# First raw-Bass version of the bidirectional selective-scan block with a routed expert FFN gate: row-pipelined over five engines, with hand-written semaphores

A Trainium2 kernel in raw Bass, reviewed for correctness before it was run.

## The reference

~~~python
import numpy as np
import jax
import jax.numpy as jnp
def _softmax(x, axis=-1):
    return jax.nn.softmax(x, axis=axis)
def _gelu(x):
    return jax.nn.gelu(x, approximate=True)
def _silu(x):
    return jax.nn.silu(x)
def _sigmoid(x):
    return jax.nn.sigmoid(x)
def _layernorm(x, axis=-1, eps=1e-05):
    m = jnp.mean(x, axis=axis, keepdims=True)
    v = jnp.var(x, axis=axis, keepdims=True)
    return (x - m) / jnp.sqrt(v + eps)
def _scatter_add(tgt, idx, src, axis=0):
    return tgt.at[idx].add(src)
def _segment_sum(src, seg, n):
    return jax.ops.segment_sum(src, seg, n)
kernel_name = 'mk_recurrent_d1_jaxref_r4_5c5fb3'
def setup_inputs(seed: int=0):
    np.random.seed(seed)
    _w = jnp.asarray
    def _L0_attn_setup():
        import jax, jax.numpy as jnp
        import numpy as np
        D_INNER, D_STATE, DT_RANK = (256, 16, 32)
        def _selective_scan(x, x_proj_w, dt_proj_w, dt_proj_b, A_log, Dp):
            A = -jnp.exp(A_log)
            dbc = jnp.einsum('bld,nd->bln', x, x_proj_w)
            delta, Bm, Cm = jnp.split(dbc, [DT_RANK, DT_RANK + D_STATE], axis=-1)
            delta = jax.nn.softplus(jnp.einsum('blr,dr->bld', delta, dt_proj_w) + dt_proj_b)
            deltaA = jnp.exp(delta[..., None] * A)
            BX = delta[..., None] * Bm[:, :, None, :] * x[..., None]
            def comb(e1, e2):
                a1, b1 = e1
                a2, b2 = e2
                return (a2 * a1, a2 * b1 + b2)
            _, hs = jax.lax.associative_scan(comb, (deltaA, BX), axis=1)
            y = jnp.einsum('blds,bls->bld', hs, Cm)
            return y + Dp * x
        key = jax.random.key(seed)
        ks = jax.random.split(key, 12)
        B, L = (4, 512)
        A_row = jnp.log(jnp.arange(1, D_STATE + 1, dtype=jnp.float32))
        A_log = jnp.tile(A_row[None, :], (D_INNER, 1))
        s = 0.02
        return {'x': jax.random.normal(ks[0], (B, L, D_INNER), jnp.float32), 'x_proj_w': jax.random.normal(ks[1], (DT_RANK + 2 * D_STATE, D_INNER), jnp.float32) * s, 'dt_proj_w': jax.random.normal(ks[2], (D_INNER, DT_RANK), jnp.float32) * DT_RANK ** (-0.5), 'dt_proj_b': jax.random.normal(ks[3], (D_INNER,), jnp.float32) * 0.1 - 4.0, 'A_log': A_log, 'D': jnp.ones((D_INNER,), jnp.float32), 'x_proj_b_w': jax.random.normal(ks[4], (DT_RANK + 2 * D_STATE, D_INNER), jnp.float32) * s, 'dt_proj_b_w': jax.random.normal(ks[5], (D_INNER, DT_RANK), jnp.float32) * DT_RANK ** (-0.5), 'dt_proj_b_b': jax.random.normal(ks[6], (D_INNER,), jnp.float32) * 0.1 - 4.0, 'A_b_log': A_log, 'D_b': jnp.ones((D_INNER,), jnp.float32)}
    _L0_attn_in = _L0_attn_setup()
    def _L0_ffn_setup():
        import jax, jax.numpy as jnp
        import numpy as np
        B, S, H = (8, 1024, 256)
        NAV = 128
        E = 8
        F = 2 * H
        key = jax.random.key(seed)
        ks = jax.random.split(key, 12)
        def w(k, shape, fan_in):
            return jax.random.normal(k, shape, dtype=jnp.float32) / np.sqrt(fan_in)
        return {'hidden_states': jax.random.normal(ks[0], (B, S, H), dtype=jnp.float32), 'Wp1': w(ks[1], (H, NAV), H), 'bp1': jnp.zeros((NAV,), jnp.float32), 'Wp2': w(ks[2], (NAV, E), NAV), 'bp2': jnp.zeros((E,), jnp.float32), 'W1': w(ks[3], (E, H, F), H), 'b1': jnp.zeros((E, F), jnp.float32), 'W2': w(ks[4], (E, F, H), F), 'b2': jnp.zeros((E, H), jnp.float32), 'Wo': w(ks[5], (H, H), H), 'bo': jnp.zeros((H,), jnp.float32)}
    _L0_ffn_in = _L0_ffn_setup()
    _d = {'L0_attn_x': _L0_attn_in['x'], 'L0_attn_x_proj_w': _L0_attn_in['x_proj_w'], 'L0_attn_dt_proj_w': _L0_attn_in['dt_proj_w'], 'L0_attn_dt_proj_b': _L0_attn_in['dt_proj_b'], 'L0_attn_A_log': _L0_attn_in['A_log'], 'L0_attn_D': _L0_attn_in['D'], 'L0_attn_x_proj_b_w': _L0_attn_in['x_proj_b_w'], 'L0_attn_dt_proj_b_w': _L0_attn_in['dt_proj_b_w'], 'L0_attn_dt_proj_b_b': _L0_attn_in['dt_proj_b_b'], 'L0_attn_A_b_log': _L0_attn_in['A_b_log'], 'L0_attn_D_b': _L0_attn_in['D_b'], 'L0_ffn_Wp1': _L0_ffn_in['Wp1'], 'L0_ffn_bp1': _L0_ffn_in['bp1'], 'L0_ffn_Wp2': _L0_ffn_in['Wp2'], 'L0_ffn_bp2': _L0_ffn_in['bp2'], 'L0_ffn_W1': _L0_ffn_in['W1'], 'L0_ffn_b1': _L0_ffn_in['b1'], 'L0_ffn_W2': _L0_ffn_in['W2'], 'L0_ffn_b2': _L0_ffn_in['b2'], 'L0_ffn_Wo': _L0_ffn_in['Wo'], 'L0_ffn_bo': _L0_ffn_in['bo']}
    _x0 = _d['L0_attn_x']
    _d['L0_attn_x'] = jax.random.normal(jax.random.fold_in(jax.random.key(seed), 1), (32, 512, 256), dtype=_x0.dtype)
    del _x0
    return _d
def reference(L0_attn_x, L0_attn_x_proj_w, L0_attn_dt_proj_w, L0_attn_dt_proj_b, L0_attn_A_log, L0_attn_D, L0_attn_x_proj_b_w, L0_attn_dt_proj_b_w, L0_attn_dt_proj_b_b, L0_attn_A_b_log, L0_attn_D_b, L0_ffn_Wp1, L0_ffn_bp1, L0_ffn_Wp2, L0_ffn_bp2, L0_ffn_W1, L0_ffn_b1, L0_ffn_W2, L0_ffn_b2, L0_ffn_Wo, L0_ffn_bo):
    def _L0_attn_ref(x, x_proj_w, dt_proj_w, dt_proj_b, A_log, D, x_proj_b_w, dt_proj_b_w, dt_proj_b_b, A_b_log, D_b):
        import jax, jax.numpy as jnp
        import numpy as np
        D_INNER, D_STATE, DT_RANK = (256, 16, 32)
        def _selective_scan(x, x_proj_w, dt_proj_w, dt_proj_b, A_log, Dp):
            A = -jnp.exp(A_log)
            dbc = jnp.einsum('bld,nd->bln', x, x_proj_w)
            delta, Bm, Cm = jnp.split(dbc, [DT_RANK, DT_RANK + D_STATE], axis=-1)
            delta = jax.nn.softplus(jnp.einsum('blr,dr->bld', delta, dt_proj_w) + dt_proj_b)
            deltaA = jnp.exp(delta[..., None] * A)
            BX = delta[..., None] * Bm[:, :, None, :] * x[..., None]
            def comb(e1, e2):
                a1, b1 = e1
                a2, b2 = e2
                return (a2 * a1, a2 * b1 + b2)
            _, hs = jax.lax.associative_scan(comb, (deltaA, BX), axis=1)
            y = jnp.einsum('blds,bls->bld', hs, Cm)
            return y + Dp * x
        y = _selective_scan(x, x_proj_w, dt_proj_w, dt_proj_b, A_log, D)
        xb = x[:, ::-1]
        yb = _selective_scan(xb, x_proj_b_w, dt_proj_b_w, dt_proj_b_b, A_b_log, D_b)
        return y + yb[:, ::-1]
    def _L0_ffn_ref(hidden_states, Wp1, bp1, Wp2, bp2, W1, b1, W2, b2, Wo, bo):
        import jax, jax.numpy as jnp
        import numpy as np
        B, S, H = (8, 1024, 256)
        NAV = 128
        E = 8
        F = 2 * H
        last = hidden_states[:, -1, :]
        logits = jax.nn.gelu(last @ Wp1 + bp1, approximate=False) @ Wp2 + bp2
        action_probs = jax.nn.softmax(logits, axis=-1)
        sel = jnp.argmax(action_probs, axis=-1)
        w1 = W1[sel]
        w2 = W2[sel]
        h = jax.nn.gelu(jnp.einsum('bsh,bhf->bsf', hidden_states, w1) + b1[sel][:, None, :], approximate=False)
        reasoned = jnp.einsum('bsf,bfh->bsh', h, w2) + b2[sel][:, None, :]
        out = reasoned @ Wo + bo
        return hidden_states + 0.3 * out
    x = L0_attn_x
    xn = _layernorm(x, axis=-1)
    s = _L0_attn_ref(xn, L0_attn_x_proj_w, L0_attn_dt_proj_w, L0_attn_dt_proj_b, L0_attn_A_log, L0_attn_D, L0_attn_x_proj_b_w, L0_attn_dt_proj_b_w, L0_attn_dt_proj_b_b, L0_attn_A_b_log, L0_attn_D_b)
    g = _silu(_L0_ffn_ref(xn, L0_ffn_Wp1, L0_ffn_bp1, L0_ffn_Wp2, L0_ffn_bp2, L0_ffn_W1, L0_ffn_b1, L0_ffn_W2, L0_ffn_b2, L0_ffn_Wo, L0_ffn_bo))
    x = x + s * g
    return x
_drawn_inputs = setup_inputs
def setup_inputs(seed=0):
    import zlib
    import numpy as np
    out = dict(_drawn_inputs(seed))
    spreads = {'L0_attn_D': (1.0, 0.2),
     'L0_attn_D_b': (1.0, 0.2),
     'L0_ffn_bp1': (0.0, 0.1),
     'L0_ffn_bp2': (0.0, 0.1),
     'L0_ffn_b1': (0.0, 0.774),
     'L0_ffn_b2': (0.0, 0.505),
     'L0_ffn_bo': (0.0, 0.496)}
    factors = {'L0_attn_x_proj_w': 8.0,
     'L0_attn_dt_proj_w': 8.0,
     'L0_attn_dt_proj_b': 8.0,
     'L0_attn_A_log': 8.0,
     'L0_attn_x_proj_b_w': 8.0,
     'L0_attn_dt_proj_b_w': 8.0,
     'L0_attn_dt_proj_b_b': 8.0,
     'L0_attn_A_b_log': 8.0}
    for name, (base, spread) in spreads.items():
        noise = np.random.default_rng([zlib.crc32(name.encode()), seed]).standard_normal(out[name].shape)
        drawn = base * np.exp(spread * noise) if base else spread * noise
        out[name] = jnp.asarray(drawn.astype(out[name].dtype))
    for name, factor in factors.items():
        out[name] = (out[name] * factor).astype(out[name].dtype)
    return out
~~~

## The kernel

A first version; none has passed the check yet.

The kernel normalises each batch row, runs a forward and a backward selective scan over 16 states each, evaluates the expert chosen by a router, and stores `x + s * silu(ffn)`. While row `row` goes through its 32 scan steps, the projections, softplus and FFN of `row + 1` run in the gaps through one shared PSUM bank, `pf`. B and C are broadcast over partitions by bf16 selector matmuls on a three-way split. The states are summed on the PE into `yps`, and the finished sums are copied out and transposed back to tokens during the first steps of the next row.

~~~python
import concourse.bass as bass
from concourse import mybir
from contextlib import ExitStack
def mamba_moe_block(nc, x, xw_f, dtw_f, dtb_f, alog_f, d_f, xw_b, dtw_b, dtb_b, alog_b, d_b,
                    wp1, bp1, wp2, bp2, w1, b1, w2, b2, wo, bo, out):
    f32, bf16, u32 = mybir.dt.float32, mybir.dt.bfloat16, mybir.dt.uint32
    ALU, ACT = mybir.AluOpType, mybir.ActivationFunctionType
    NB, T, D = x.shape
    P = 128
    DT = D // P
    C = T // P
    N = alog_f.shape[1]
    R = dtw_f.shape[1]
    NE, _, F = w1.shape
    FT = F // P
    H = P // 2
    STEPS = 2 * N
    UNITS = 17
    RING = 4
    AHEAD = 3
    EPS = 1e-5
    RESET = 3e38
    LEAST_RATE = 1e-36
    ctx = ExitStack()
    with ctx:
        def sb(name, shape, dt=f32):
            return ctx.enter_context(nc.sbuf_tensor(name, shape, dt))
        def pb(name):
            return ctx.enter_context(nc.psum_tensor(name, [P, T], f32))
        def sem(name):
            return ctx.enter_context(nc.semaphore(name))
        ident = sb("ident", [P, P])
        ident2 = sb("ident2", [P, H])
        sel3a = sb("sel3a", [96, 32])
        sel3 = sb("sel3", [96, 32])
        selector = sb("selector", [96, 32, P], bf16)
        ones_row = sb("ones_row", [1, P])
        eps = sb("eps", [P, 1])
        xw_raw = sb("xw_raw", [P, D])
        dtw_raw = sb("dtw_raw", [P, DT, 2 * R])
        wx_delta = sb("wx_delta", [P, DT, 2 * R])
        wx_bc = sb("wx_bc", [P, 2, DT, 96])
        dtw = sb("dtw", [2 * R, DT, P])
        dtb = sb("dtb", [P, 2, DT])
        alog = sb("alog", [P, 2, DT, N])
        rate = sb("rate", [P, 2, DT, N])
        dskip = sb("dskip", [P, 2, DT])
        dsum = sb("dsum", [P, DT])
        diag_d = sb("diag_d", [P, DT, H])
        wo_sb = sb("wo_sb", [P, DT, D])
        bo_row = sb("bo_row", [1, D])
        xl = sb("xl", [NB, D])
        xl_stats = sb("xl_stats", [NB, 6])
        xl_mv = sb("xl_mv", [NB, 2])
        xl_ln = sb("xl_ln", [NB, 1])
        xl_rs = sb("xl_rs", [NB, 1])
        xl_shift = sb("xl_shift", [NB, 1])
        xnl = sb("xnl", [NB, D])
        xlT = sb("xlT", [P, DT, NB])
        wp1_sb = sb("wp1_sb", [P, DT, P])
        bp1_sb = sb("bp1_sb", [P, 1])
        wp2_sb = sb("wp2_sb", [P, NE])
        bp2_row = sb("bp2_row", [1, NE])
        hA = sb("hA", [P, NB])
        lmax = sb("lmax", [NB, 8])
        lneg = sb("lneg", [NB, 1])
        lexp = sb("lexp", [NB, NE])
        lsum = sb("lsum", [NB, 1])
        lrec = sb("lrec", [NB, 1])
        probs = sb("probs", [NB, NE])
        pmax = sb("pmax", [NB, 8])
        pidx = sb("pidx", [NB, 8], u32)
        expert_row = sb("expert_row", [1, NB], u32)
        xin = sb("xin", [P, C, D])
        stats = sb("stats", [P, C, 6])
        mv = sb("mv", [P, C, 2])
        lnv = sb("lnv", [P, C])
        rs = sb("rs", [P, C])
        shift = sb("shift", [P, C])
        xn = sb("xn", [P, C, D])
        xnT = sb("xnT", [P, DT, T])
        dpr = sb("dpr", [2 * R, T])
        bc3 = sb("bc3", [96, 2, 2, T], bf16)
        rest = sb("rest", [96, 2, T])
        mid = sb("mid", [96, 2, T], bf16)
        ex = sb("ex", [P, 2, DT, T])
        relu = sb("relu", [P, 2, DT, T])
        one_ex = sb("one_ex", [P, 2, DT, T])
        lg = sb("lg", [P, 2, DT, T])
        delta = sb("delta", [P, 2, 2, DT, T])
        dx = sb("dx", [P, 2, 2, DT, T])
        w1_sb = sb("w1_sb", [P, DT, F])
        w2_sb = sb("w2_sb", [P, FT, D])
        b1_sb = sb("b1_sb", [P, FT])
        b2_sb = sb("b2_sb", [P, DT])
        hT = sb("hT", [P, FT, T])
        rT = sb("rT", [P, DT, T])
        zz = sb("zz", [P, C, D])
        gate = sb("gate", [P, 2, C, D])
        b_sb = sb("b_sb", [P, RING, T])
        bx = sb("bx", [P, RING, DT, T])
        hs = sb("hs", [P, 2, DT, T])
        hc = sb("hc", [P, RING, DT, T])
        ysb = sb("ysb", [P, 2, T])
        xres = sb("xres", [P, C, D])
        og = sb("og", [P, C, D])
        decay = [pb("decay0"), pb("decay1")]
        cps = [pb("c0"), pb("c1")]
        bps = pb("b0")
        yps = [pb("y0"), pb("y1")]
        pf = pb("front_bank")
        s_wload, s_rload = sem("weights_loaded"), sem("router_loaded")
        s_ident0, s_ident, s_const, s_sel = (sem(n) for n in ("ident0", "ident_ready", "const_ready", "sel_ready"))
        s_wT, s_wev, s_aexp, s_rate = (sem(n) for n in ("wT_ready", "wT_copied", "a_exp", "rate_ready"))
        s_rv, s_ra, s_rp = sem("router_dve"), sem("router_act"), sem("router_pe")
        s_sel_row = sem("expert_row_ready")
        s_x, s_xr, s_w = sem("x_loaded"), sem("xres_loaded"), sem("expert_loaded")
        s_bn, s_mv, s_ln, s_rs, s_shift = (sem(n) for n in ("bn_done", "mv_done", "ln_done", "rs_done", "shift_done"))
        s_xn, s_xnT = sem("xn_done"), sem("xnT_done")
        s_pf, s_pffree = sem("front_bank_full"), sem("front_bank_free")
        s_dpr, s_hi, s_rest, s_mid, s_lo = (sem(n) for n in ("dpr_done", "hi_done", "rest_done", "mid_done", "lo_done"))
        s_abs, s_relu, s_ex, s_onex, s_lg = (sem(n) for n in ("abs_done", "relu_done", "ex_done", "onex_done", "lg_done"))
        s_corr, s_sum, s_delta, s_dx, s_reset = (sem(n) for n in ("corr_done", "sum_done", "delta_done", "dx_done", "reset_done"))
        s_gelu, s_r, s_zz, s_gate = (sem(n) for n in ("gelu_done", "r_done", "zz_done", "gate_done"))
        s_bps, s_bsb, s_bx = sem("b_psum"), sem("b_sbuf"), sem("bx_done")
        s_decay, s_scan, s_cps, s_hc, s_red = (sem(n) for n in ("decay_done", "scan_done", "c_psum", "hc_done", "sum_states_done"))
        s_yev, s_y, s_yfree = sem("y_copied"), sem("y_tokens"), sem("y_tokens_free")
        s_yg, s_out, s_store = sem("yg_done"), sem("out_done"), sem("stored")
        def wait(eng, s, value):
            if not isinstance(value, int) or value > 0:
                eng.wait_ge(s, value)
        def rows(body):
            def run(eng):
                for par in range(2):
                    body(par, par, False)
                if NB > 4:
                    with eng.Fori(1, NB // 2 - 1) as i:
                        for par in range(2):
                            body(i * 2 + par, par, False)
                for par in range(2):
                    body(NB - 2 + par, par, par == 1)
            return run
        x_rows = x.rearrange("b (p c) d -> b p (c d)", c=C)
        out_rows = out.rearrange("b (p c) d -> b p (c d)", c=C)
        w1_v = w1.rearrange("e (k p) f -> e p k f", p=P)
        w2_v = w2.rearrange("e (k p) d -> e p k d", p=P)
        b1_v = b1.rearrange("e (k p) -> e p k", p=P)
        b2_v = b2.rearrange("e (k p) -> e p k", p=P)
        def one(view, row):
            return view[row] if isinstance(row, int) else view[bass.ds(row, 1)].squeeze(0)
        block = ctx.enter_context(nc.Block())
        @block.sync
        def _(sp):
            sp.dma_start(xl[:, :], x[:, T - 1, :]).then_inc(s_rload, 16)
            sp.dma_start(wp1_sb[:, :, :], wp1.rearrange("(k p) n -> p k n", p=P)).then_inc(s_rload, 16)
            sp.dma_start(bp1_sb[:, :], bp1.rearrange("(p a) -> p a", a=1)).then_inc(s_rload, 16)
            sp.dma_start(wp2_sb[:, :], wp2).then_inc(s_rload, 16)
            sp.dma_start(bp2_row[:, :], bp2.rearrange("(a n) -> a n", a=1)).then_inc(s_rload, 16)
            sp.dma_start(xin[:, :, :], x_rows[0].rearrange("p (c d) -> p c d", c=C)).then_inc(s_x, 16)
            for g, w in enumerate((xw_f, xw_b)):
                sp.dma_start(xw_raw[64 * g:64 * g + 64, :], w).then_inc(s_wload, 16)
            for g, w in enumerate((dtw_f, dtw_b)):
                sp.dma_start(dtw_raw[:, :, R * g:R * g + R], w.rearrange("(k p) r -> p k r", p=P)).then_inc(s_wload, 16)
            for g, (bias, al, dd) in enumerate(((dtb_f, alog_f, d_f), (dtb_b, alog_b, d_b))):
                sp.dma_start(dtb[:, g, :], bias.rearrange("(k p) -> p k", p=P), allow_slow_non_contiguous=True).then_inc(s_wload, 16)
                sp.dma_start(alog[:, g, :, :], al.rearrange("(k p) n -> p k n", p=P)).then_inc(s_wload, 16)
                sp.dma_start(dskip[:, g, :], dd.rearrange("(k p) -> p k", p=P), allow_slow_non_contiguous=True).then_inc(s_wload, 16)
            sp.dma_start(wo_sb[:, :, :], wo.rearrange("(k p) n -> p k n", p=P)).then_inc(s_wload, 16)
            sp.dma_start(bo_row[:, :], bo.rearrange("(a n) -> a n", a=1)).then_inc(s_wload, 16)
            sp.wait_ge(s_rv, 10)
            sp.dma_start(expert_row[:, :], pidx[:, 0:1], allow_slow_non_contiguous=True).then_inc(s_sel_row, 16)
            sp.wait_ge(s_sel_row, 16)
            def load_expert(row):
                wait(sp, s_r, row * 2)
                sel = sp.value_load(expert_row[0:1, row:row + 1] if isinstance(row, int) else expert_row[0:1, bass.ds(row, 1)],
                                    min_val=0, max_val=NE - 1)
                sp.dma_start(w1_sb[:, :, :], one(w1_v, sel)).then_inc(s_w, 16)
                sp.dma_start(w2_sb[:, :, :], one(w2_v, sel)).then_inc(s_w, 16)
                sp.dma_start(b1_sb[:, :], one(b1_v, sel), allow_slow_non_contiguous=True).then_inc(s_w, 16)
                sp.dma_start(b2_sb[:, :], one(b2_v, sel), allow_slow_non_contiguous=True).then_inc(s_w, 16)
            def load_x(row):
                wait(sp, s_xn, row * C)
                sp.dma_start(xin[:, :, :].rearrange("p c d -> p (c d)"), one(x_rows, row)).then_inc(s_x, 16)
            def store(row):
                wait(sp, s_out, row + 1)
                sp.dma_start(one(out_rows, row), og[:, :, :].rearrange("p c d -> p (c d)")).then_inc(s_store, 16)
            def load_residual(row):
                wait(sp, s_out, row)
                sp.dma_start(xres[:, :, :].rearrange("p c d -> p (c d)"), one(x_rows, row)).then_inc(s_xr, 16)
            load_expert(0)
            def body(row, par, last):
                if not last:
                    load_x(row + 1)
                    load_expert(row + 1)
                if isinstance(row, int) and row == 0:
                    load_residual(row)
                else:
                    store(row - 1)
                    load_residual(row)
            rows(body)(sp)
            store(NB - 1)
            sp.wait_ge(s_store, 16 * NB)
        @block.gpsimd
        def _(pool):
            nc.gpsimd.memset(ident[:, :], 0.0).then_inc(s_ident0, 1)
            nc.gpsimd.memset(ones_row[:, :], 1.0).then_inc(s_const, 1)
            nc.gpsimd.memset(eps[:, :], EPS).then_inc(s_const, 1)
            pool.wait_ge(s_ident0, 1)
            nc.gpsimd.affine_select(out=ident[:, :], in_=ident[:, :], compare_op=ALU.not_equal, fill=1.0, base=0,
                                    pattern=[[-1, P]], channel_multiplier=1).then_inc(s_ident, 1)
            def low_part(row, par, g):
                pool.wait_ge(s_mid, row * 4 + 2 * g + 2)
                nc.gpsimd.tensor_tensor(bc3[64:96, par, g, :], rest[64:96, g, :], mid[64:96, g, :],
                                        ALU.subtract).then_inc(s_lo, 1)
            def times_b(row, par, s):
                g = s // N
                pool.wait_ge(s_bsb, row * STEPS + s + 1)
                if s % N == 0:
                    pool.wait_ge(s_dx, row * 2 + g + 1)
                wait(pool, s_scan, row * 2 * STEPS + 2 * (s - RING) + 2)
                nc.gpsimd.tensor_tensor(bx[:, s % RING, :, :], dx[:, par, g, :, :],
                                        b_sb[:, s % RING, :].unsqueeze(1).broadcast_to([P, DT, T]),
                                        ALU.mult).then_inc(s_bx, 1)
            for g in range(2):
                low_part(0, 0, g)
            def body(row, par, last):
                for s in range(STEPS):
                    times_b(row, par, s)
                    if not last and s in (10, 12):
                        low_part(row + 1, 1 - par, (s - 10) // 2)
            rows(body)(pool)
        @block.scalar
        def _(act):
            A = nc.scalar.activation
            act.wait_ge(s_wload, 12 * 16)
            A(rate[:, :, :, :].rearrange("p a k n -> p (a k n)"), alog[:, :, :, :].rearrange("p a k n -> p (a k n)"),
              ACT.Exp).then_inc(s_aexp, 1)
            act.wait_ge(s_const, 2)
            act.wait_ge(s_rv, 2)
            A(xl_ln[:, :], xl_mv[:, 1:2], ACT.Ln, bias=eps[0:NB, :]).then_inc(s_ra, 1)
            act.wait_ge(s_ra, 1)
            A(xl_rs[:, :], xl_ln[:, :], ACT.Exp, scale=-0.5).then_inc(s_ra, 1)
            act.wait_ge(s_rv, 3)
            A(xnl[:, :], xl[:, :], ACT.Identity, scale=xl_rs[:, :], bias=xl_shift[:, :]).then_inc(s_ra, 1)
            act.wait_ge(s_rp, 2)
            A(hA[:, :], pf[:, 256:256 + NB], ACT.Gelu, bias=bp1_sb[:, :]).then_inc(s_ra, 1)
            act.wait_ge(s_rv, 6)
            A(lexp[:, :], pf[0:NB, 384:384 + NE], ACT.Exp, bias=lneg[:, :], accum_out=lsum[:, :]).then_inc(s_ra, 1)
            def normalise_scale(row):
                act.wait_ge(s_mv, row * C + C)
                wait(act, s_shift, row)
                A(lnv[:, :], mv[:, :, 1], ACT.Ln, bias=eps[:, :]).then_inc(s_ln, 1)
                act.wait_ge(s_ln, row + 1)
                A(rs[:, :], lnv[:, :], ACT.Exp, scale=-0.5).then_inc(s_rs, 1)
            def normalise(row):
                act.wait_ge(s_shift, row + 1)
                wait(act, s_zz, row * 2)
                for c in range(C):
                    A(xn[:, c, :], xin[:, c, :], ACT.Identity, scale=rs[:, c:c + 1], bias=shift[:, c:c + 1]).then_inc(s_xn, 1)
            def copy_xnT(row, k):
                act.wait_ge(s_pf, row * UNITS + k + 1)
                if k == 0:
                    wait(act, s_red, (row - 1) * STEPS + 1)
                    wait(act, s_dx, row * 2)
                A(xnT[:, k, :].rearrange("p (q c) -> p c q", c=C), pf[:, :].rearrange("p (c q) -> p c q", c=C),
                  ACT.Copy).then_inc(s_xnT, 1)
                act.wait_ge(s_xnT, row * 2 + k + 1)
                act.sem_inc(s_pffree, 1)
            def copy_delta_low(row):
                act.wait_ge(s_pf, row * UNITS + 3)
                A(dpr[:, :], pf[0:2 * R, :], ACT.Copy).then_inc(s_pffree, 1)
            def high_part(row, par, g):
                act.wait_ge(s_pf, row * UNITS + 4 + g)
                wait(act, s_bps, (row - 1) * STEPS)
                A(bc3[:, par, g, :], pf[0:96, :], ACT.Copy).then_inc(s_hi, 1)
            def middle_part(row, par, g):
                act.wait_ge(s_rest, row * 2 + g + 1)
                A(bc3[32:64, par, g, :], rest[32:64, g, :], ACT.Copy).then_inc(s_mid, 1)
                wait(act, s_lo, row * 2 - 1 + g)
                A(mid[64:96, g, :], rest[64:96, g, :], ACT.Copy).then_inc(s_mid, 1)
            def absolute(row, q):
                g, k = q // DT, q % DT
                act.wait_ge(s_pf, row * UNITS + 6 + q)
                wait(act, s_corr, (row - 1) * 2 + g + 1)
                A(ex[:, g, k, :], pf[:, :], ACT.Abs, bias=dtb[:, g, k:k + 1]).then_inc(s_abs, 1)
                wait(act, s_delta, (row - 1) * 2 + g + 1)
                A(relu[:, g, k, :], pf[:, :], ACT.Relu, bias=dtb[:, g, k:k + 1]).then_inc(s_pffree, 1)
            def exp_abs(row, g):
                act.wait_ge(s_abs, row * 4 + 2 * g + 2)
                A(ex[:, g, :, :], ex[:, g, :, :], ACT.Exp, scale=-1.0).then_inc(s_ex, 1)
            def one_plus(row, g):
                act.wait_ge(s_ex, row * 2 + g + 1)
                wait(act, s_sum, (row - 1) * 2 + g + 1)
                A(one_ex[:, g, :, :], ex[:, g, :, :], ACT.Copy, bias=1.0).then_inc(s_onex, 1)
            def log_one_plus(row, g):
                wait(act, s_delta, (row - 1) * 2 + g + 1)
                act.wait_ge(s_onex, row * 2 + g + 1)
                A(lg[:, g, :, :], one_ex[:, g, :, :], ACT.Ln).then_inc(s_lg, 1)
            def gelu(row, j):
                act.wait_ge(s_pf, row * UNITS + 10 + j)
                act.wait_ge(s_w, row * 64 + 64)
                A(hT[:, j, :], pf[:, :], ACT.Gelu, bias=b1_sb[:, j:j + 1]).then_inc(s_pffree, 1)
            def reasoned(row, k):
                act.wait_ge(s_pf, row * UNITS + 14 + k)
                A(rT[:, k, :], pf[:, :], ACT.Identity, bias=b2_sb[:, k:k + 1]).then_inc(s_r, 1)
                act.wait_ge(s_r, row * 2 + k + 1)
                act.sem_inc(s_pffree, 1)
            def silu(row, par):
                act.wait_ge(s_zz, row * 2 + 2)
                wait(act, s_yg, (row - 1) * 2)
                A(gate[:, par, :, :], zz[:, :, :], ACT.Silu).then_inc(s_gate, 1)
            def front(row, par, s):
                if s == 1:
                    normalise_scale(row)
                if s == 2:
                    normalise(row)
                if s in (4, 5):
                    copy_xnT(row, s - 4)
                if s == 7:
                    copy_delta_low(row)
                if s in (8, 10):
                    high_part(row, par, (s - 8) // 2)
                if s in (9, 11):
                    middle_part(row, par, (s - 9) // 2)
                if s in (12, 13):
                    absolute(row, s - 12)
                if s == 14:
                    exp_abs(row, 0)
                if s == 15:
                    one_plus(row, 0)
                if s == 16:
                    log_one_plus(row, 0)
                if s in (17, 18):
                    absolute(row, s - 15)
                if s == 19:
                    exp_abs(row, 1)
                if s == 20:
                    one_plus(row, 1)
                if s == 21:
                    log_one_plus(row, 1)
                if s in (23, 24, 25, 26):
                    gelu(row, s - 23)
                if s in (28, 29):
                    reasoned(row, s - 28)
                if s == 31:
                    silu(row, par)
            def copy_b(row, s):
                act.wait_ge(s_bps, row * STEPS + s + 1)
                wait(act, s_bx, row * STEPS + s - RING + 1)
                A(b_sb[:, s % RING, :], bps[:, :], ACT.Copy).then_inc(s_bsb, 1)
            def copy_y(row):
                act.wait_ge(s_red, row * STEPS + STEPS)
                wait(act, s_y, row * 2)
                for k in range(2):
                    A(ysb[:, k, :], yps[k][:, :], ACT.Copy).then_inc(s_yev, 1)
            for s in range(STEPS):
                front(0, 0, s)
            for s in range(AHEAD - 1):
                copy_b(0, s)
            def body(row, par, last):
                for s in range(STEPS):
                    g, n = s // N, s % N
                    for k in range(DT):
                        if n == 0:
                            act.wait_ge(s_reset, row * 4 + g * 2 + 2)
                        wait(act, s_scan, row * 2 * STEPS + 2 * (s - 1) + k + 1)
                        A(decay[k][:, :], delta[:, par, g, k, :], ACT.Exp, scale=rate[:, g, k, n:n + 1]).then_inc(s_decay, 1)
                    if s + AHEAD - 1 < STEPS:
                        copy_b(row, s + AHEAD - 1)
                    elif not last:
                        copy_b(row + 1, s + AHEAD - 1 - STEPS)
                    if s == 1 and not (isinstance(row, int) and row == 0):
                        copy_y(row - 1)
                    if not last:
                        front(row + 1, 1 - par, s)
            act.wait_ge(s_rate, 1)
            rows(body)(act)
            copy_y(NB - 1)
        @block.vector
        def _(dve):
            V = nc.vector
            dve.wait_ge(s_ident, 1)
            V.tensor_tensor(ident2[:, :], ident[:, 0:H], ident[:, H:P], ALU.add).then_inc(s_sel, 1)
            V.tensor_tensor(sel3a[:, :], ident[0:96, 0:32], ident[0:96, 32:64], ALU.add).then_inc(s_sel, 1)
            dve.wait_ge(s_sel, 2)
            V.tensor_tensor(sel3[:, :], sel3a[:, :], ident[0:96, 64:96], ALU.add).then_inc(s_sel, 1)
            dve.wait_ge(s_sel, 3)
            V.tensor_copy(selector[:, :, :], sel3[:, :].unsqueeze(2).broadcast_to([96, 32, P])).then_inc(s_sel, 1)
            dve.wait_ge(s_rload, 5 * 16)
            V.bn_stats(xl_stats[:, :], xl[:, :]).then_inc(s_rv, 1)
            dve.wait_ge(s_rv, 1)
            V.bn_aggr(xl_mv[:, :], xl_stats[:, :]).then_inc(s_rv, 1)
            dve.wait_ge(s_ra, 2)
            V.scalar_tensor_tensor(xl_shift[:, :], xl_mv[:, 0:1], -1.0, xl_rs[:, :], ALU.mult, ALU.mult).then_inc(s_rv, 1)
            dve.wait_ge(s_rp, 1)
            V.tensor_copy(xlT[:, :, :], pf[:, 0:DT * NB].rearrange("p (k b) -> p k b", k=DT)).then_inc(s_rv, 1)
            dve.wait_ge(s_rp, 3)
            V.max(lmax[:, :], pf[0:NB, 384:384 + NE]).then_inc(s_rv, 1)
            dve.wait_ge(s_rv, 5)
            V.tensor_scalar(lneg[:, :], lmax[:, 0:1], -1.0, None, ALU.mult).then_inc(s_rv, 1)
            dve.wait_ge(s_ra, 5)
            V.reciprocal(lrec[:, :], lsum[:, :]).then_inc(s_rv, 1)
            dve.wait_ge(s_rv, 7)
            V.tensor_scalar(probs[:, :], lexp[:, :], lrec[:, 0:1], None, ALU.mult).then_inc(s_rv, 1)
            dve.wait_ge(s_rv, 8)
            V.max(pmax[:, :], probs[:, :]).then_inc(s_rv, 1)
            dve.wait_ge(s_rv, 9)
            V.max_index(pidx[:, :], pmax[:, :], probs[:, :]).then_inc(s_rv, 1)
            dve.wait_ge(s_wT, 1)
            wT = pf[:, 0:2 * P].rearrange("p (k g m) -> p k g m", k=DT, g=2)
            for g in range(2):
                V.tensor_copy(wx_delta[:, :, R * g:R * g + R], wT[:, :, g, 0:R]).then_inc(s_wev, 1)
                for k in range(DT):
                    V.tensor_copy(wx_bc[:, g, k, :].rearrange("p (a m) -> p a m", a=3),
                                  wT[:, k, g, R:64].unsqueeze(1).broadcast_to([P, 3, 32])).then_inc(s_wev, 1)
            V.tensor_copy(dtw[:, :, :], pf[0:2 * R, 2 * P:4 * P].rearrange("r (k m) -> r k m", k=DT)).then_inc(s_wev, 1)
            V.tensor_tensor(dsum[:, :], dskip[:, 0, :], dskip[:, 1, :], ALU.add).then_inc(s_wev, 1)
            dve.wait_ge(s_wev, 8)
            for k in range(DT):
                V.tensor_scalar(diag_d[:, k, :], ident2[:, :], dsum[:, k:k + 1], None, ALU.mult).then_inc(s_wev, 1)
            dve.wait_ge(s_aexp, 1)
            V.tensor_scalar(rate[:, :, :, :].rearrange("p a k n -> p (a k n)"), rate[:, :, :, :].rearrange("p a k n -> p (a k n)"),
                            -1.0, -LEAST_RATE, ALU.mult, ALU.min).then_inc(s_rate, 1)
            def mean_variance(row):
                dve.wait_ge(s_x, row * 16 + 16)
                wait(dve, s_shift, row)
                for c in range(C):
                    V.bn_stats(stats[:, c, :], xin[:, c, :]).then_inc(s_bn, 1)
                for c in range(C):
                    dve.wait_ge(s_bn, row * C + c + 1)
                    V.bn_aggr(mv[:, c, :], stats[:, c, :]).then_inc(s_mv, 1)
            def shift_of(row):
                dve.wait_ge(s_rs, row + 1)
                wait(dve, s_xn, row * C)
                V.scalar_tensor_tensor(shift[:, :], mv[:, :, 0], -1.0, rs[:, :], ALU.mult, ALU.mult).then_inc(s_shift, 1)
            def rest_of(row, par, g):
                dve.wait_ge(s_hi, row * 2 + g + 1)
                wait(dve, s_lo, (row - 1) * 2 + g + 1)
                V.tensor_tensor(rest[:, g, :], pf[0:96, :], bc3[:, par, g, :], ALU.subtract).then_inc(s_rest, 1)
                dve.wait_ge(s_rest, row * 2 + g + 1)
                dve.sem_inc(s_pffree, 1)
            def correction(row, g):
                dve.wait_ge(s_lg, row * 2 + g + 1)
                V.scalar_tensor_tensor(one_ex[:, g, :, :], one_ex[:, g, :, :], 1.0, ex[:, g, :, :],
                                       ALU.subtract, ALU.subtract).then_inc(s_corr, 1)
            def log1p(row, g):
                dve.wait_ge(s_corr, row * 2 + g + 1)
                V.tensor_tensor(lg[:, g, :, :], lg[:, g, :, :], one_ex[:, g, :, :], ALU.subtract).then_inc(s_sum, 1)
            def step_size(row, par, g):
                dve.wait_ge(s_sum, row * 2 + g + 1)
                dve.wait_ge(s_pffree, row * UNITS + 7 + 2 * g)
                wait(dve, s_decay, (row - 1) * 2 * STEPS)
                V.tensor_tensor(delta[:, par, g, :, :], lg[:, g, :, :], relu[:, g, :, :], ALU.add).then_inc(s_delta, 1)
            def step_x(row, par, g):
                dve.wait_ge(s_delta, row * 2 + g + 1)
                dve.wait_ge(s_xnT, row * 2 + 2)
                wait(dve, s_bx, (row - 1) * STEPS)
                V.tensor_tensor(dx[:, par, g, :, :], delta[:, par, g, :, :], xnT[:, :, :], ALU.mult).then_inc(s_dx, 1)
            def reset(row, par, g):
                dve.wait_ge(s_dx, row * 2 + g + 1)
                t0 = (T - 1) * g
                for k in range(DT):
                    V.memset(delta[:, par, g, k, t0:t0 + 1], RESET).then_inc(s_reset, 1)
            def gate_input(row, v):
                dve.wait_ge(s_pf, row * UNITS + 16 + v)
                if v == 0:
                    wait(dve, s_gate, row)
                V.scalar_tensor_tensor(zz[:, 2 * v:2 * v + 2, :], pf[:, :].rearrange("p (c d) -> p c d", c=2), 0.3,
                                       xn[:, 2 * v:2 * v + 2, :], ALU.mult, ALU.add).then_inc(s_zz, 1)
                dve.wait_ge(s_zz, row * 2 + v + 1)
                dve.sem_inc(s_pffree, 1)
            def front(row, par, s):
                if s == 0:
                    mean_variance(row)
                if s == 1:
                    shift_of(row)
                if s in (8, 10):
                    rest_of(row, par, (s - 8) // 2)
                for g, at in ((0, 16), (1, 21)):
                    if s == at + 1:
                        correction(row, g)
                    if s == at + 2:
                        log1p(row, g)
                    if s == at + 3:
                        step_size(row, par, g)
                    if s == at + 4:
                        step_x(row, par, g)
                    if s == at + 5:
                        reset(row, par, g)
                if s in (29, 30):
                    gate_input(row, s - 29)
            def output(row, par, v):
                dve.wait_ge(s_y, row * 2 + v + 1)
                dve.wait_ge(s_gate, row + 1)
                wait(dve, s_store, row * 16)
                V.tensor_tensor(og[:, 2 * v:2 * v + 2, :], yps_tok(v), gate[:, par, 2 * v:2 * v + 2, :], ALU.mult).then_inc(s_yg, 1)
                dve.wait_ge(s_yg, row * 2 + v + 1)
                dve.sem_inc(s_yfree, 1)
            def yps_tok(v):
                return pf[:, :].rearrange("p (c d) -> p c d", c=2)
            def residual(row):
                dve.wait_ge(s_yg, row * 2 + 2)
                dve.wait_ge(s_xr, row * 16 + 16)
                V.tensor_tensor(og[:, :, :], og[:, :, :], xres[:, :, :], ALU.add).then_inc(s_out, 1)
            def times_c(row, s):
                dve.wait_ge(s_scan, row * 2 * STEPS + 2 * s + 2)
                dve.wait_ge(s_cps, row * STEPS + s + 1)
                wait(dve, s_red, row * STEPS + s - RING + 1)
                V.tensor_tensor(hc[:, s % RING, :, :], hs[:, s % 2, :, :],
                                cps[s % 2][:, :].unsqueeze(1).broadcast_to([P, DT, T]), ALU.mult).then_inc(s_hc, 1)
            def scan(row, s, k):
                g = s // N
                u = slice(None) if g == 0 else slice(None, None, -1)
                dve.wait_ge(s_bx, row * STEPS + s + 1)
                dve.wait_ge(s_decay, row * 2 * STEPS + 2 * s + k + 1)
                wait(dve, s_hc, row * STEPS + s - 1)
                V.tensor_tensor_scan(hs[:, s % 2, k, u], decay[k][:, u], bx[:, s % RING, k, u], 0.0,
                                     ALU.mult, ALU.add).then_inc(s_scan, 1)
            for s in range(STEPS):
                front(0, 0, s)
            def body(row, par, last):
                for s in range(STEPS):
                    scan(row, s, 0)
                    if s:
                        times_c(row, s - 1)
                    scan(row, s, 1)
                    if not (isinstance(row, int) and row == 0):
                        if s in (3, 4):
                            output(row - 1, 1 - par, s - 3)
                        if s == 5:
                            residual(row - 1)
                    if not last:
                        front(row + 1, 1 - par, s)
                times_c(row, STEPS - 1)
            rows(body)(dve)
            for v in range(2):
                output(NB - 1, 1, v)
            residual(NB - 1)
        @block.tensor
        def _(pe):
            M = nc.tensor.matmul
            pe.wait_ge(s_ident, 1)
            pe.wait_ge(s_ra, 3)
            for k in range(DT):
                ins = nc.tensor.transpose(pf[:, k * NB:(k + 1) * NB], xnl[:, k * P:(k + 1) * P], ident[0:NB, 0:NB])
            ins.then_inc(s_rp, 1)
            pe.wait_ge(s_rv, 4)
            for k in range(DT):
                ins = M(pf[:, 256:256 + NB], wp1_sb[:, k, :], xlT[:, k, :], start=(k == 0), stop=(k == DT - 1))
            ins.then_inc(s_rp, 1)
            pe.wait_ge(s_ra, 4)
            M(pf[0:NB, 384:384 + NE], hA[:, :], wp2_sb[:, :], start=True, stop=False)
            M(pf[0:NB, 384:384 + NE], ones_row[:, 0:NB], bp2_row[:, :], start=False, stop=True).then_inc(s_rp, 1)
            pe.wait_ge(s_wload, 12 * 16)
            pe.wait_ge(s_ra, 5)
            for k in range(DT):
                nc.tensor.transpose(pf[:, k * P:(k + 1) * P], xw_raw[:, k * P:(k + 1) * P], ident[:, :])
            for k in range(DT):
                ins = nc.tensor.transpose(pf[0:2 * R, (2 + k) * P:(3 + k) * P], dtw_raw[:, k, :], ident[:, :])
            ins.then_inc(s_wT, 1)
            pe.wait_ge(s_wev, 10)
            pe.wait_ge(s_sel, 4)
            def unit(row, u):
                wait(pe, s_pffree, row * UNITS + u)
                if u == 0:
                    wait(pe, s_yfree, (row - 1) * 2)
            def transpose_xn(row, k):
                unit(row, k)
                for c in range(C):
                    pe.wait_ge(s_xn, row * C + C)
                    ins = nc.tensor.transpose(pf[:, c * P:(c + 1) * P], xn[:, c, k * P:(k + 1) * P], ident[:, :])
                ins.then_inc(s_pf, 1)
            def project_delta(row):
                unit(row, 2)
                pe.wait_ge(s_xnT, row * 2 + 2)
                for k in range(DT):
                    ins = M(pf[0:2 * R, :], wx_delta[:, k, :], xnT[:, k, :], start=(k == 0), stop=(k == DT - 1))
                ins.then_inc(s_pf, 1)
            def project_bc(row, g):
                unit(row, 3 + g)
                for k in range(DT):
                    ins = M(pf[0:96, :], wx_bc[:, g, k, :], xnT[:, k, :], start=(k == 0), stop=(k == DT - 1))
                ins.then_inc(s_pf, 1)
            def expand_delta(row, q):
                g, k = q // DT, q % DT
                unit(row, 5 + q)
                M(pf[:, :], dtw[R * g:R * g + R, k, :], dpr[R * g:R * g + R, :], start=True, stop=True).then_inc(s_pf, 1)
            def ffn_in(row, j):
                unit(row, 9 + j)
                pe.wait_ge(s_w, row * 64 + 64)
                for k in range(DT):
                    ins = M(pf[:, :], w1_sb[:, k, j * P:(j + 1) * P], xnT[:, k, :], start=(k == 0), stop=(k == DT - 1))
                ins.then_inc(s_pf, 1)
            def ffn_out(row, m):
                unit(row, 13 + m)
                for j in range(FT):
                    ins = M(pf[:, :], w2_sb[:, j, m * P:(m + 1) * P], hT[:, j, :], start=(j == 0), stop=(j == FT - 1))
                ins.then_inc(s_pf, 1)
            def ffn_final(row, v):
                unit(row, 15 + v)
                for h in range(2):
                    c, to = 2 * v + h, pf[:, h * D:(h + 1) * D]
                    for k in range(DT):
                        M(to, rT[:, k, :].rearrange("p (q c) -> p c q", c=C)[:, c, :], wo_sb[:, k, :], start=(k == 0), stop=False)
                    ins = M(to, ones_row[:, :], bo_row[:, :], start=False, stop=True)
                ins.then_inc(s_pf, 1)
            def front(row, s):
                if s in (3, 4):
                    transpose_xn(row, s - 3)
                if s == 6:
                    project_delta(row)
                if s in (7, 9):
                    project_bc(row, (s - 7) // 2)
                if s in (11, 12):
                    expand_delta(row, s - 11)
                if s in (16, 17):
                    expand_delta(row, s - 14)
                if s in (22, 23, 24, 25):
                    ffn_in(row, s - 22)
                if s in (27, 28):
                    ffn_out(row, s - 27)
                if s in (29, 30):
                    ffn_final(row, s - 29)
            def broadcast_b(row, par, s):
                wait(pe, s_bsb, row * STEPS + s)
                if s == 0:
                    pe.wait_ge(s_lo, row * 2 + 2)
                g, n = s // N, s % N
                M(bps[:, :], selector[:, n, :], bc3[:, par, g, :], start=True, stop=True).then_inc(s_bps, 1)
            def broadcast_c(row, par, s):
                wait(pe, s_hc, row * STEPS + s - 1)
                g, n = s // N, s % N
                M(cps[s % 2][:, :], selector[:, N + n, :], bc3[:, par, g, :], start=True, stop=True).then_inc(s_cps, 1)
            def skip_term(row):
                wait(pe, s_yev, row * 2)
                for k in range(DT):
                    for i in range(2):
                        M(yps[i][H * k:H * k + H, :], diag_d[H * i:H * i + H, k, :], xnT[H * i:H * i + H, k, :],
                          start=True, stop=False, skip_group_check=True)
            def add_state(row, s):
                pe.wait_ge(s_hc, row * STEPS + s + 1)
                for k in range(DT):
                    for i in range(2):
                        ins = M(yps[i][H * k:H * k + H, :], ident2[H * i:H * i + H, :], hc[H * i:H * i + H, s % RING, k, :],
                                start=False, stop=(s == STEPS - 1), skip_group_check=True)
                ins.then_inc(s_red, 1)
            def tokens_of_y(row, v):
                wait(pe, s_yfree, row * 2 + v)
                pe.wait_ge(s_pffree, (row + 2) * UNITS) if not (isinstance(row, int) and row == NB - 1) else pe.wait_ge(s_pffree, NB * UNITS)
                pe.wait_ge(s_yev, row * 2 + 2)
                for h in range(2):
                    for i in range(2):
                        to = pf[:, h * D:(h + 1) * D].rearrange("p (k a m) -> p a k m", k=DT, a=2)[:, i]
                        ins = nc.tensor.transpose(to, ysb[:, i, :].rearrange("p (q c) -> p c q", c=C)[:, 2 * v + h, :], ident[:, :])
                ins.then_inc(s_y, 1)
            for s in range(STEPS):
                front(0, s)
            for s in range(AHEAD):
                broadcast_b(0, 0, s)
            broadcast_c(0, 0, 0)
            def body(row, par, last):
                for s in range(STEPS):
                    if s == 0:
                        skip_term(row)
                    if s + 1 < STEPS:
                        broadcast_c(row, par, s + 1)
                    elif not last:
                        broadcast_c(row + 1, 1 - par, 0)
                    if s + AHEAD < STEPS:
                        broadcast_b(row, par, s + AHEAD)
                    elif not last:
                        broadcast_b(row + 1, 1 - par, s + AHEAD - STEPS)
                    if s in (1, 2) and not (isinstance(row, int) and row == 0):
                        tokens_of_y(row - 1, s - 1)
                    if not last:
                        front(row + 1, s)
                    add_state(row, s)
            rows(body)(pe)
            for v in range(2):
                tokens_of_y(NB - 1, v)
_INS = ["L0_attn_x", "L0_attn_x_proj_w", "L0_attn_dt_proj_w", "L0_attn_dt_proj_b", "L0_attn_A_log", "L0_attn_D",
        "L0_attn_x_proj_b_w", "L0_attn_dt_proj_b_w", "L0_attn_dt_proj_b_b", "L0_attn_A_b_log", "L0_attn_D_b",
        "L0_ffn_Wp1", "L0_ffn_bp1", "L0_ffn_Wp2", "L0_ffn_bp2", "L0_ffn_W1", "L0_ffn_b1", "L0_ffn_W2", "L0_ffn_b2",
        "L0_ffn_Wo", "L0_ffn_bo"]
def kernel(**inputs):
    import numpy as _np
    import concourse.bacc as _bacc
    from concourse.bass_utils import run_bass_kernel_spmd as _run
    nc = _bacc.Bacc("TRN2", target_bir_lowering=False, num_devices=1)
    arrays, args = {}, []
    for name in _INS:
        a = _np.ascontiguousarray(inputs[name])
        arrays[f"in_{name}_dram"] = a
        args.append(nc.dram_tensor(f"in_{name}_dram", a.shape, mybir.dt.from_np(a.dtype), kind="ExternalInput").ap())
    out = nc.dram_tensor("out_0_dram", inputs["L0_attn_x"].shape, mybir.dt.float32, kind="ExternalOutput").ap()
    mamba_moe_block(nc, *args, out)
    r = _run(nc, [arrays], core_ids=[0])
    return r.results[0]["out_0_dram"]
~~~

## The check

The check is the build for the chip, then a run in the instruction-level simulator with its race detector on. The run must end, and the outputs must be finite and agree with the reference within bounds. The ways it can end:

A. it passes
B. a data race: two accesses to the same memory (SBUF, PSUM or DRAM) that nothing orders, a PSUM bank conflict among them
C. a semaphore race: a wait that different increments can meet, or an increment or clear that is not ordered with a wait and can change what the wait sees
D. deadlock or hang: instructions wait on each other for ever, whether the build finds the cycle, the simulator stops, or the run times out
E. NaN or inf turns up in an output or on the way
F. wrong values: finite, but they differ from the reference by more than the check allows
G. a read of memory that was never written or still holds another tile's data, or an access out of bounds
H. the build refuses the kernel: no space, an operand or instruction that the hardware rules do not allow, or a check of the builder such as low-precision accumulation
I. the chip stops the program with an error

## The review, before the run

**Space.** The SBUF tensors add up to about 206,900 bytes per partition, against roughly 208 KiB usable (the Trainium skill, "SBUF — State Buffer"). PSUM uses 2 `decay`, 2 `cps`, 1 `bps`, 2 `yps` and 1 `pf`, which is all eight banks. It fits, with little slack.

**Setup.** `s_wload` gets 12 DMAs, `s_rload` 5, `s_rv` 10, `s_wev` 3+3+1+1+2 = 10 and `s_sel` 4. Every wait matches. The router's use of `pf` is a strict PE/DVE/ACT chain.

**`pf`.** There are 17 units per row. Frees are 2 (`copy_xnT`), 1, 2 (`rest_of`), 4, 4, 2 and 2 = 17. Each unit waits for the previous free, so the increments from ACT and DVE are totally ordered. `tokens_of_y` takes the bank after `(row + 2) * UNITS` frees, and `unit(row, 0)` waits on `s_yfree`. This is safe.

**Rings.**
- `bx` waits on `s_scan` four steps back, `b_sb` on `s_bx`, and `hc` on `s_red`.
- `hs` and `cps` wait on `s_hc` two steps back.
- Each `decay` bank waits on its own previous scan.
- `delta`, `dx`, `gate` and `bc3` alternate by row parity. The C reads of `bc3` two rows back are covered by the later `s_pf` wait, because PE matmuls finish in order.

**PSUM accumulation.** The four `skip_term` matmuls start disjoint quadrants of two banks, and `add_state` adds with `start=False`. The second half of `ffn_final` clears only bits, after the first half is complete.

**Numerics.** The softplus correction keeps tiny values. `RESET` times a large rate becomes -inf, and exp of that is 0. The three bf16 parts preserve B and C.

**Prologue and row 0.** The front of row 0 and the 32 steps of `body(0)` can be followed without a cycle. At each step the PE issues its B and C broadcasts before the front unit and `add_state`, so ACT and DVE always find their inputs.

**Row turnover (least trust).** This is the first time `yps` is reused, so `body(1)` has to be followed in each engine's program order.

- PE, step 0, begins with `if s == 0: skip_term(row)`, whose first line is `wait(pe, s_yev, row * 2)`. For row 1 that means `s_yev >= 2`.
- Only `copy_y` increments `s_yev`, so PE waits for both copies of `copy_y(0)`.
- Later in the same PE step comes `broadcast_b(row, par, s + AHEAD)`, which is `broadcast_b(1, ·, 3)`.
- Before `body(1)` the PE has issued all 32 B broadcasts of row 0, plus indices 0, 1 and 2 of row 1 at steps 29, 30 and 31. `s_bps` therefore stands at 35.
- ACT, step 0, runs `copy_b(1, 2)`, which needs 35 and passes.
- ACT, step 1, runs its decays. They pass, because `scan(1, 0, ·)` has its `bx`. Then comes `copy_b(row, s + AHEAD - 1)`, which is `copy_b(1, 3)`. It waits for `s_bps >= 1*32 + 3 + 1 = 36`.
- `copy_y(row - 1)` comes after that call in the same ACT step.

So PE waits for `copy_y(0)`, which sits behind ACT's wait for `s_bps = 36`. That increment belongs to `broadcast_b(1, ·, 3)`, which sits behind PE's wait for `s_yev = 2`. Both streams are in order and nothing else increments either semaphore.

DVE then stops in `shift_of(2)` waiting for `s_rs`. Pool stops waiting for `s_bsb`, and SP at `store(0)`. Nothing breaks the cycle. Placing `copy_y` ahead of `copy_b` at step 1, or `skip_term` after the step's broadcasts, would remove it.

**What could come earlier.** A few forms depend on the builder: the `[1, NB]` from `[NB, 1]` DMA, the three-dimensional transpose output in `tokens_of_y`, and the reversed slices in `scan`. A refusal there would come before any run. No unordered access was found in setup or row 0.

Chances: A 2%, B 3%, C 2%, D 82%, E 1%, F 2%, G 1%, H 6%, I 1%.

Forecast: D.

## The result

The version produced NaN or inf.

~~~text
NonfiniteError: dt.float32@delta_set:[[4096, 128], [1, 512]]_scaled_and_biased has 128 nonfinite elements, 0.1953125%
~~~

## The repair

A later version passed the same check. Against the failing version:

~~~diff
--- before.py
+++ after.py
@@ -19,8 +19,6 @@
     RING = 4
     AHEAD = 3
     EPS = 1e-5
-    RESET = 3e38
-    LEAST_RATE = 1e-36
     ctx = ExitStack()
     with ctx:
         def sb(name, shape, dt=f32):
@@ -120,7 +118,7 @@
         s_pf, s_pffree = sem("front_bank_full"), sem("front_bank_free")
         s_dpr, s_hi, s_rest, s_mid, s_lo = (sem(n) for n in ("dpr_done", "hi_done", "rest_done", "mid_done", "lo_done"))
         s_abs, s_relu, s_ex, s_onex, s_lg = (sem(n) for n in ("abs_done", "relu_done", "ex_done", "onex_done", "lg_done"))
-        s_corr, s_sum, s_delta, s_dx, s_reset = (sem(n) for n in ("corr_done", "sum_done", "delta_done", "dx_done", "reset_done"))
+        s_corr, s_sum, s_delta, s_dx = (sem(n) for n in ("corr_done", "sum_done", "delta_done", "dx_done"))
         s_gelu, s_r, s_zz, s_gate = (sem(n) for n in ("gelu_done", "r_done", "zz_done", "gate_done"))
         s_bps, s_bsb, s_bx = sem("b_psum"), sem("b_sbuf"), sem("bx_done")
         s_decay, s_scan, s_cps, s_hc, s_red = (sem(n) for n in ("decay_done", "scan_done", "c_psum", "hc_done", "sum_states_done"))
@@ -208,10 +206,6 @@
             pool.wait_ge(s_ident0, 1)
             nc.gpsimd.affine_select(out=ident[:, :], in_=ident[:, :], compare_op=ALU.not_equal, fill=1.0, base=0,
                                     pattern=[[-1, P]], channel_multiplier=1).then_inc(s_ident, 1)
-            def low_part(row, par, g):
-                pool.wait_ge(s_mid, row * 4 + 2 * g + 2)
-                nc.gpsimd.tensor_tensor(bc3[64:96, par, g, :], rest[64:96, g, :], mid[64:96, g, :],
-                                        ALU.subtract).then_inc(s_lo, 1)
             def times_b(row, par, s):
                 g = s // N
                 pool.wait_ge(s_bsb, row * STEPS + s + 1)
@@ -221,13 +215,9 @@
                 nc.gpsimd.tensor_tensor(bx[:, s % RING, :, :], dx[:, par, g, :, :],
                                         b_sb[:, s % RING, :].unsqueeze(1).broadcast_to([P, DT, T]),
                                         ALU.mult).then_inc(s_bx, 1)
-            for g in range(2):
-                low_part(0, 0, g)
             def body(row, par, last):
                 for s in range(STEPS):
                     times_b(row, par, s)
-                    if not last and s in (10, 12):
-                        low_part(row + 1, 1 - par, (s - 10) // 2)
             rows(body)(pool)
         @block.scalar
         def _(act):
@@ -362,15 +352,15 @@
                     g, n = s // N, s % N
                     for k in range(DT):
                         if n == 0:
-                            act.wait_ge(s_reset, row * 4 + g * 2 + 2)
+                            act.wait_ge(s_delta, row * 2 + g + 1)
                         wait(act, s_scan, row * 2 * STEPS + 2 * (s - 1) + k + 1)
                         A(decay[k][:, :], delta[:, par, g, k, :], ACT.Exp, scale=rate[:, g, k, n:n + 1]).then_inc(s_decay, 1)
+                    if s == 1 and not (isinstance(row, int) and row == 0):
+                        copy_y(row - 1)
                     if s + AHEAD - 1 < STEPS:
                         copy_b(row, s + AHEAD - 1)
                     elif not last:
                         copy_b(row + 1, s + AHEAD - 1 - STEPS)
-                    if s == 1 and not (isinstance(row, int) and row == 0):
-                        copy_y(row - 1)
                     if not last:
                         front(row + 1, 1 - par, s)
             act.wait_ge(s_rate, 1)
@@ -420,7 +410,7 @@
                 V.tensor_scalar(diag_d[:, k, :], ident2[:, :], dsum[:, k:k + 1], None, ALU.mult).then_inc(s_wev, 1)
             dve.wait_ge(s_aexp, 1)
             V.tensor_scalar(rate[:, :, :, :].rearrange("p a k n -> p (a k n)"), rate[:, :, :, :].rearrange("p a k n -> p (a k n)"),
-                            -1.0, -LEAST_RATE, ALU.mult, ALU.min).then_inc(s_rate, 1)
+                            -1.0, None, ALU.mult).then_inc(s_rate, 1)
             def mean_variance(row):
                 dve.wait_ge(s_x, row * 16 + 16)
                 wait(dve, s_shift, row)
@@ -439,6 +429,10 @@
                 V.tensor_tensor(rest[:, g, :], pf[0:96, :], bc3[:, par, g, :], ALU.subtract).then_inc(s_rest, 1)
                 dve.wait_ge(s_rest, row * 2 + g + 1)
                 dve.sem_inc(s_pffree, 1)
+            def low_part(row, par, g):
+                dve.wait_ge(s_mid, row * 4 + 2 * g + 2)
+                V.tensor_tensor(bc3[64:96, par, g, :], rest[64:96, g, :], mid[64:96, g, :],
+                                ALU.subtract).then_inc(s_lo, 1)
             def correction(row, g):
                 dve.wait_ge(s_lg, row * 2 + g + 1)
                 V.scalar_tensor_tensor(one_ex[:, g, :, :], one_ex[:, g, :, :], 1.0, ex[:, g, :, :],
@@ -456,11 +450,6 @@
                 dve.wait_ge(s_xnT, row * 2 + 2)
                 wait(dve, s_bx, (row - 1) * STEPS)
                 V.tensor_tensor(dx[:, par, g, :, :], delta[:, par, g, :, :], xnT[:, :, :], ALU.mult).then_inc(s_dx, 1)
-            def reset(row, par, g):
-                dve.wait_ge(s_dx, row * 2 + g + 1)
-                t0 = (T - 1) * g
-                for k in range(DT):
-                    V.memset(delta[:, par, g, k, t0:t0 + 1], RESET).then_inc(s_reset, 1)
             def gate_input(row, v):
                 dve.wait_ge(s_pf, row * UNITS + 16 + v)
                 if v == 0:
@@ -476,6 +465,8 @@
                     shift_of(row)
                 if s in (8, 10):
                     rest_of(row, par, (s - 8) // 2)
+                if s in (10, 12):
+                    low_part(row, par, (s - 10) // 2)
                 for g, at in ((0, 16), (1, 21)):
                     if s == at + 1:
                         correction(row, g)
@@ -485,8 +476,6 @@
                         step_size(row, par, g)
                     if s == at + 4:
                         step_x(row, par, g)
-                    if s == at + 5:
-                        reset(row, par, g)
                 if s in (29, 30):
                     gate_input(row, s - 29)
             def output(row, par, v):
@@ -660,8 +649,6 @@
             broadcast_c(0, 0, 0)
             def body(row, par, last):
                 for s in range(STEPS):
-                    if s == 0:
-                        skip_term(row)
                     if s + 1 < STEPS:
                         broadcast_c(row, par, s + 1)
                     elif not last:
@@ -674,6 +661,8 @@
                         tokens_of_y(row - 1, s - 1)
                     if not last:
                         front(row + 1, s)
+                    if s == 0:
+                        skip_term(row)
                     add_state(row, s)
             rows(body)(pe)
             for v in range(2):
~~~

## Which parts matter

Each of these was run through the same check:

- only the part of the repair at lines 229 to 373 (from `if not last and s in (10, 12):`) of the failing version: produced NaN or inf, as before
- only the part of the repair at lines 423 to 442 (from `-1.0, -LEAST_RATE, ALU.mult, ALU.min).then_inc(s_rate, 1)`) of the failing version: produced NaN or inf, as before
- only the part of the repair at lines 488 to 677 (from `if s == at + 5:`) of the failing version: deadlocked ("DeadlockException: Deadlock detected! / simulate(): machine quiescent with 49 timeline(s) still parked — deadlock: /   core 0 I-128: parked on SemWait { wait: SyncWait { sync_type: semaphore, id: 122, ant_name: Some("xn_done"), wait_mode: sem_ge_imm, wait_value: Some(8), wait_reg: None }, receive_overhead_ns: 0 }")
- the repair without its part at lines 22 to 123 (from `RESET = 3e38`) of the failing version: passed the check
- the repair without its part at lines 211 to 225 (from `def low_part(row, par, g):`) of the failing version: failed with a data race ("RaceCondition: Single-core race (core 0) / WRITE(bc3) without proper synchronization with prior op WRITE(bc3) which is Pool instruction #10, but this WRITE is only synchronized with Pool instructions through #9. / Prior Instruction I-315 :  PL TensorTensor wait:S[mid_done]>=2 out=[dt.bfloat16@bc3_set+131072:[[2048, 32], [1, 512]]] in=[dt.float32@rest_set+65536:[[1024, 32], [1, 512]], dt.bfloat16@mid_set+65536:[[1024, 32], [1, 512]]] op=AluOpType.subtract  update:S[lo_done]++1")

## Why

**The fault.** Three lines meet:

- `RESET = 3e38`
- `V.memset(delta[:, par, g, k, t0:t0 + 1], RESET)`, which overwrites one time step of the step sizes
- `A(decay[k][:, :], delta[:, par, g, k, :], ACT.Exp, scale=rate[:, g, k, n:n + 1])`, which scales that column before the exponential

The aim was a decay of zero at the first step of each scan. The float32 limit is about 3.4e38, so RESET leaves room for a factor of about 1.13.

`A_log` is 8·log(n + 1), so `rate` is -(n + 1)^8. At n = 0 the rate is -1, and the product -3e38 is finite. At n = 1 the rate is -256, and the product is about -7.7e40, which becomes -inf. Without the factor 8 the rate would be -2, and that overflows too.

**The message.** The operand is `delta_set:[[4096, 128], [1, 512]]` without an offset, so it is the slice with `par`, `g` and `k` all 0. For `g` = 0, `t0` is 0: one bad column in each of 128 partitions. 128 of 65,536 elements is 0.1953125%, as printed. The first such ACTIVATE with n = 1 is step 1 of row 0. The name ends in `_scaled_and_biased`, so the check looks at the value before the table, although exp(-inf) would be 0.

**What removes it.** By reading, the cure is dropping `reset` and its call; no run makes that change with ACT's wait and nothing else. The values lose nothing: each `tensor_tensor_scan` starts from `0.0`, so the first state is decay·0 + `bx` whatever finite decay stands there. The reset was redundant.

ACT's wait must change with it, from `s_reset` to `s_delta`. The run of lines 488 to 677 alone shows this. It drops the call but keeps `act.wait_ge(s_reset, row * 4 + g * 2 + 2)`. That wait opens the first decay of ACT's `body(0)`, ahead of `front(1, ...)`, which would raise `xn_done` to 8. Nothing increments `s_reset` any more. Three places wait for 8; by reading, PE and DVE stop before theirs, so the printed waiter is SP in `load_x(2)`.

**What does not remove it.**

- Lines 229 to 373 alone leave the memset in place, and the inf remains.
- Lines 423 to 442 alone drop `LEAST_RATE`, which only kept small rates away from zero, and the inf remains.
- Lines 22 to 123 are leftover declarations. The repair passes without them.
- Moving `low_part` from Pool to DVE must be done whole. Without lines 211 to 225, row 0's parts are written by both engines, and `bc3` races. No run shows that the Pool version was wrong.

**The row-turnover cycle.** The repair also puts `copy_y` before `copy_b` and `skip_term` after the broadcasts.

- In the failing code, PE's step 0 of `body(1)` has `skip_term(1)`, waiting for `s_yev` ≥ 2, ahead of `broadcast_b(1, ·, 3)`.
- ACT's step 1 has `copy_b(1, 3)`, waiting for `s_bps` ≥ 36, ahead of `copy_y(0)`.

By reading, each waits for the other. The run stopped in row 0, so it never came to this. No run fixes the overflow and keeps the old order, so the deadlock itself is not run. Nor is a smaller RESET run.

## On a chip

The overflow would probably do no harm on a chip: the Trainium skill, "ScalarE: Activation LUTs", states that the affine is applied before the lookup and that exp of -inf was measured as 0, the decay wanted there. So here the checker objects to an intermediate value. The row-turnover cycle, if it is as read, would hang a chip as well; that rests on the code alone.

## The review in hindsight

The step that went wrong is in Numerics: "`RESET` times a large rate becomes -inf, and exp of that is 0." The review saw the very value that stopped the run and closed it by the final result. It assumed that an infinity between the scale and the table does not count. The check demands finite outputs, and case E covers a NaN or inf on the way, so E at 1% was not supported.

The rate need not be large, either. 3.4e38 / 3e38 is about 1.13, and the second state already has rate -256. Working out n = 1 would have placed the overflow at step 1 of row 0. That is a row earlier than the cycle the review chose, so it had to come before that cycle even if the cycle is real.

The `0.0` initial state in `tensor_tensor_scan` would also have shown that the reset had no purpose.

The cycle between `skip_term` and `copy_b` still holds by reading, and the repair reorders both places the review named. No run shows it, and the one deadlock shown has another cause, the missing `s_reset` increments.

## What to carry to other kernels

When a huge sentinel is written into data that is later scaled, multiply it by the largest factor and compare with 3.4e38. The check can inspect an ACTIVATE's input after scale and bias, so an infinity that the function maps to 0 can still fail. Before adding such a reset, see whether the scan's initial value already gives the result. When a step is removed, find every wait on its semaphore and point it at the remaining producer that the waiter still depends on, as the repair does with `s_delta`, and when work moves to another engine, move every copy of it.
